# A change to a kernel

A Trainium2 kernel in Tile for eight cores. Each change is traced through the code before it is run; then its result is given, and at the end why.

## The inputs

From the reference program:

~~~python
kernel_name = 'mk_recurrent_d1_jaxref_r8_3e0b0f'
~~~

The reference program's inputs, by name, type and shape, before any split over the cores:

~~~text
L0_attn_x: bfloat16 [8, 512, 128]
L0_attn_Wq: bfloat16 [128, 128]
L0_attn_Wk: bfloat16 [128, 128]
L0_attn_Wv: bfloat16 [128, 128]
L0_attn_Wo: bfloat16 [128, 128]
L0_attn_compressibility: bfloat16 [16, 1, 1]
L0_attn_phase_threshold: bfloat16 [16, 1, 1]
L0_ffn_norm1_w: bfloat16 [128]
L0_ffn_norm2_w: bfloat16 [128]
L0_ffn_wq: bfloat16 [128, 128]
L0_ffn_wk: bfloat16 [128, 128]
L0_ffn_wv: bfloat16 [128, 128]
L0_ffn_wo: bfloat16 [128, 128]
L0_ffn_router_w: bfloat16 [128, 8]
L0_ffn_sh_gate: bfloat16 [128, 256]
L0_ffn_sh_up: bfloat16 [128, 256]
L0_ffn_sh_down: bfloat16 [256, 128]
L0_ffn_e_gate: bfloat16 [8, 128, 256]
L0_ffn_e_up: bfloat16 [8, 128, 256]
L0_ffn_e_down: bfloat16 [8, 256, 128]
~~~

## The kernel

This version passes the check below. Lines that stand in the diff are not repeated here, as marked.

~~~python
import numpy as np
import ml_dtypes
import concourse.bass as bass
import concourse.tile as tile
from concourse import mybir
F32 = mybir.dt.float32
BF = mybir.dt.bfloat16
F16 = mybir.dt.float16
AF = mybir.ActivationFunctionType
OP = mybir.AluOpType
AX = mybir.AxisListType
RSQ8 = 8.0**-0.5
def input_shard_spec():
    return {"L0_attn_x": (("core_a", "core_b", "hbm"), None, None)}
# ... lines 15 to 23 stand in the diff
    selA = np.zeros((16, 4, 128), np.float32)
    for g in range(2):
        for pp in range(128):
            i, b, r = pp // 32, (pp % 32) // 16, pp % 16
            h = 4 * i + 2 * g + b
            if r < 8:
                selA[h, 2 * g, pp] = 1.0
            elif r == 8:
                selA[h, 2 * g + 1, pp] = 1.0
    f32 = np.concatenate([maskB, maskA, oneA, iota, ident], axis=1).astype(np.float32)
# ... lines 34 to 40 stand in the diff
    nc = tc.nc
    out = outs[0]
    cf_np, sA_np, cb_np, sE_np = _consts()
    cf_d = nc.inline_tensor(cf_np, name="consts_f")
    sA_d = nc.inline_tensor(sA_np, name="consts_sa")
    cb_d = nc.inline_tensor(cb_np, name="consts_b")
    sE_d = nc.inline_tensor(sE_np, name="consts_se")
    I = {k[3:]: v[tuple(slice(None) for _ in v.shape)] for k, v in ins.items()}
# ... lines 49 to 61 stand in the diff
        nc.scalar.dma_start(out=cb[:], in_=cb_d[:, :])
        wA = sb("wA", [128, 4, 128], BF)
        small = sb("small", [128, 4], BF)
        nc.scalar.dma_start(out=small[0:16, 2:3], in_=I["attn_compressibility"].rearrange("h a b -> h (a b)"))
        nc.sync.dma_start(out=wA[:, 0, :], in_=I["attn_Wq"][:, :])
        nc.scalar.dma_start(out=small[0:16, 3:4], in_=I["attn_phase_threshold"].rearrange("h a b -> h (a b)"))
        nc.sync.dma_start(out=wA[:, 1, :], in_=I["attn_Wk"][:, :])
        nc.scalar.preload_act_table_set("natural_log_exp_and_others")
        selA = sb("selA", [16, 512])
        nc.sync.dma_start(out=selA[:], in_=sA_d[:, :])
        cf = sb("cf", cf_np.shape)
        nc.sync.dma_start(out=cf[:], in_=cf_d[:, :])
        wB = sb("wB", [128, 4, 128], BF)
        nc.gpsimd.dma_start(out=wA[:, 2, :], in_=I["attn_Wv"][:, :])
        nc.gpsimd.dma_start(out=wB[:, 0, :], in_=I["ffn_wq"][:, :])
        nc.sync.dma_start(out=wB[:, 1, :], in_=I["ffn_wk"][:, :])
        nc.sync.dma_start(out=small[:, 0:1], in_=I["ffn_norm1_w"].unsqueeze(1))
        nc.sync.dma_start(out=wB[:, 2, :], in_=I["ffn_wv"][:, :])
        nc.sync.dma_start(out=wA[:, 3, :], in_=I["attn_Wo"][:, :])
        nc.sync.dma_start(out=wB[:, 3, :], in_=I["ffn_wo"][:, :])
        nc.sync.dma_start(out=small[:, 1:2], in_=I["ffn_norm2_w"].unsqueeze(1))
        rw = sb("rw", [128, 8], BF)
        nc.sync.dma_start(out=rw[:], in_=I["ffn_router_w"][:, :])
        selE = sb("selE", [8, 1024], BF)
        nc.sync.dma_start(out=selE[:], in_=sE_d[:, :])
        gw = sb("gw", [128, 9, 256], BF)
        uw = sb("uw", [128, 9, 256], BF)
        dw = sb("dw", [128, 9, 2, 128], BF)
        nc.sync.dma_start(out=gw[:, 8, :], in_=I["ffn_sh_gate"][:, :])
        nc.sync.dma_start(out=uw[:, 8, :], in_=I["ffn_sh_up"][:, :])
        nc.sync.dma_start(out=dw[:, 8], in_=I["ffn_sh_down"].rearrange("(f p) d -> p f d", p=128))
        for h in range(2):
            es = slice(4 * h, 4 * h + 4)
            nc.sync.dma_start(out=gw[:, es, :], in_=I["ffn_e_gate"][es].rearrange("e d f -> d e f"))
            nc.sync.dma_start(out=uw[:, es, :], in_=I["ffn_e_up"][es].rearrange("e d f -> d e f"))
            nc.sync.dma_start(
# ... lines 98 to 107 stand in the diff
        nc.gpsimd.memset(wqA[:].bitcast(F32), 0.0)
        nc.gpsimd.memset(wkA[:].bitcast(F32), 0.0)
        vA = sb("vA", [128, 16, 2, 96], BF)
        vB = sb("vB", [128, 16, 2, 96], F16)
        for v in (vA, vB):
            nc.gpsimd.memset(v[:, :, :, 16:48].bitcast(F32), 0.0)
            for mh in range(2):
                nc.gpsimd.memset(v[:, :, mh, :].rearrange("p a (m c) -> p a m c", c=48)[:, :, :, 8:16], 1.0)
        st = sb("st", [128, 4, 6])
        mv = sb("mv", [128, 4, 2])
        for t in range(4):
            nc.vector.bn_stats(st[:, t, :], x[:, t, :])
        for t in range(4):
            nc.vector.bn_aggr(mv[:, t, :], st[:, t, :])
        vv = sb("vv", [128, 2, 4])
        nc.vector.tensor_scalar(vv[:, 0, :], mv[:, :, 1], 1e-5, None, op0=OP.add)
        nc.vector.tensor_scalar(vv[:, 1, :], mv[:, :, 1], 1.0 + 1e-6, 1e-11, op0=OP.mult, op1=OP.add)
        lv = sb("lv", [128, 2, 4])
        nc.scalar.activation(lv[:], vv[:], AF.Ln)
        rr = sb("rr", [128, 2, 4])
        nc.scalar.activation(rr[:], lv[:], AF.Exp, scale=-0.5)
        rA, rB = rr[:, 0, :], rr[:, 1, :]
        xn = sb("xn", [128, 4, 128], BF)
        hn = sb("hn", [128, 4, 128])
        xn32 = sb("xn32", [128, 4, 128])
        for t in range(4):
            nc.vector.tensor_scalar(xn[:, t, :], x[:, t, :], mv[:, t, 0:1], rA[:, t : t + 1], op0=OP.subtract, op1=OP.mult)
        sv = sb("sv", [16, 8])
        nc.scalar.activation(sv[:, 0:1], small[0:16, 2:3], AF.Abs)
        nc.scalar.activation(sv[:, 1:2], sv[:, 0:1], AF.Exp, scale=-1.0)
        nc.scalar.activation(sv[:, 2:3], sv[:, 1:2], AF.Ln, bias=1.0)
        nc.vector.tensor_scalar(sv[:, 3:4], small[0:16, 2:3], 0.0, 1e-6, op0=OP.max, op1=OP.add)
        nc.vector.tensor_tensor(sv[:, 4:5], sv[:, 2:3], sv[:, 3:4], op=OP.add)
# ... lines 141 to 453 stand in the diff
                    for f in range(2):
                        nc.tensor.matmul(pu[:, 256 * f : 256 * f + 256], lhsT=uw[:, e, 128 * f : 128 * f + 128], rhs=src, start=True, stop=True)
                    sg = wrk.tile([128, 512], BF, tag="sg", name="sg", bufs=4)
# ... lines 457 to 471 stand in the diff
~~~

## The check

Each version is built for the chip and then run in the instruction-level simulator with its race detector on. The run must end, and the outputs must be finite and agree with the reference within bounds. A version can fail by a data race, a semaphore race, a deadlock, NaN or inf, wrong values, a read of memory that it has not written, or a refusal by the build. The simulator fills memory that was never written with NaN and refuses most reads of bytes that still belong to an earlier tile. Tile gives a tile its slot at its first write; tiles of one tag take their slots in the order in which the code first writes them, while other ready work may be reordered; a deadlock over slots is found when the kernel is built. The race detector takes semaphore waits and drains, with what follows from them, as order. Queue order serves between TensorE's matmuls and transposes, except in the row-tile case below; on another engine it does not order a compute instruction's write after an earlier compute instruction's read, whatever the distance. It also counts as data races, when nothing orders them, two engines on one PSUM bank and 32-partition quadrant, reads included; two matmuls from different row tiles of one tiling mode into one bank and quadrant; and two Pool instructions in which different Q7 cores both read or both write the same 16 partitions, the cores being counted from each operand's start partition. A wait on an engine's compute instruction covers its earlier compute instructions. Most reads of SBUF or PSUM bytes last written under another tensor's name are refused, padding included.

## Change 1, to the kernel above

~~~diff
--- before.py
+++ after.py
@@ -15,9 +15,9 @@
 def _consts():
     p = np.arange(128)
     ident = np.eye(128, dtype=np.float32)
-    negmask = -(p[:, None] <= p[None, :]).astype(np.float32)
+    causal = (p[:, None] <= p[None, :]).astype(np.float32)
     rep = (p % 32) // 8
-    maskB = np.stack([rep % 2, rep // 2], axis=1).astype(np.float32)
+    maskB = np.stack([rep == 2, rep == 1, np.where(p % 32 // 2 == 12, -1.0, 0.0)], axis=1).astype(np.float32)
     maskA = (((p[:, None] % 32) // 16 == np.arange(2)[None, :]) & (p[:, None] % 16 < 8)).astype(np.float32)
     oneA = (((p[:, None] % 32) // 16 == np.arange(2)[None, :]) & (p[:, None] % 16 == 8)).astype(np.float32)
     iota = np.tile(np.arange(8, dtype=np.float32)[None, :], (128, 1))
@@ -34,7 +34,7 @@
     selE = np.zeros((8, 8, 128), np.float32)
     for e in range(8):
         selE[e, e, :] = 1.0
-    bf = np.concatenate([ident, negmask, negmask], axis=1)
+    bf = np.concatenate([ident, causal, causal], axis=1)
     b16 = ml_dtypes.bfloat16
     return f32, selA.reshape(16, 512), bf.astype(b16), selE.reshape(8, 1024).astype(b16)
 def kernel(tc, ins, outs):
@@ -49,13 +49,15 @@
     with (
         tc.sbuf_pool(name="cst", bufs=1) as cst,
         tc.sbuf_pool(name="wrk", bufs=2) as wrk,
-        tc.psum_pool(name="pss", bufs=2) as pss,
-        tc.psum_pool(name="psw", bufs=4) as psw,
+        tc.psum_pool(name="pss", bufs=3) as pss,
+        tc.psum_pool(name="psa", bufs=1) as psa,
     ):
         def sb(name, shape, dt=F32):
             return cst.tile(list(shape), dt, name=name)
-        def pw(shape=(128, 512), dt=F32):
-            return psw.tile(list(shape), dt, tag="w", name="w")
+        def ps2(dt=F32):
+            return pss.tile([128, 2, 512 if dt == F32 else 1024], dt, tag="s", name="s")
+        def bankof(tag, shape=(128, 512), dt=F32):
+            return psa.tile(list(shape), dt, tag=tag, name=tag)
         x = sb("x", [128, 4, 128], BF)
         nc.sync.dma_start(out=x[:], in_=I["attn_x"][0].rearrange("(p t) d -> p t d", t=4))
         cb = sb("cb", cb_np.shape, BF)
@@ -98,10 +100,10 @@
                 out=dw[:, es].rearrange("p e f d -> p (e f) d"),
                 in_=I["ffn_e_down"][es].rearrange("e (f p) d -> p (e f) d", p=128),
             )
-        maskB, maskA, oneA, iota = cf[:, 0:2], cf[:, 2:4], cf[:, 4:6], cf[:, 6:14]
-        identf = cf[:, 14:142]
-        identb, negmask = cb[:, 0:128], cb[:, 128:384]
-        mhalf = sb("mhalf", [128, 4])
+        maskB, oneB, maskA, oneA, iota = cf[:, 0:2], cf[:, 2:3], cf[:, 3:5], cf[:, 5:7], cf[:, 7:15]
+        identf = cf[:, 15:143]
+        identb, causal = cb[:, 0:128], cb[:, 128:384]
+        mhalf = sb("mhalf", [128, 2])
         nc.gpsimd.memset(mhalf[:], -0.5)
         wqA = sb("wqA", [128, 2, 128], BF)
         wkA = sb("wkA", [128, 2, 128], BF)
@@ -141,313 +143,334 @@
         nc.vector.reciprocal(sv[:, 5:6], sv[:, 4:5])
         nc.vector.tensor_scalar(sv[:, 6:7], sv[:, 5:6], RSQ8, None, op0=OP.mult)
         nc.vector.scalar_tensor_tensor(sv[:, 7:8], small[0:16, 3:4], -1.0, sv[:, 5:6], op0=OP.mult, op1=OP.mult)
-        ptw = pw((128, 512), BF)
+        ptw = ps2(BF)
         for n in range(2):
-            nc.tensor.transpose(ptw[:, 128 * n : 128 * n + 128], wA[:, n, :], identb)
+            nc.tensor.transpose(ptw[:, 0, 128 * n : 128 * n + 128], wA[:, n, :], identb)
         for n, dst in enumerate((wqA, wkA)):
-            src = ptw[:, 128 * n : 128 * n + 128].rearrange("p (i g c) -> p g i c", i=4, g=2)
+            src = ptw[:, 0, 128 * n : 128 * n + 128].rearrange("p (i g c) -> p g i c", i=4, g=2)
             for g in range(2):
                 d = dst[:, g, :].rearrange("p (c s) -> p c s", s=16)[:, :, 0:8]
                 nc.scalar.activation(d, src[:, g].rearrange("p i (b d) -> p i b d", b=2), AF.Copy)
-        psc = pw((128, 4))
+        pxt = ps2(BF)
+        for t in range(4):
+            nc.tensor.transpose(pxt[:, 0, 128 * t : 128 * t + 128], xn[:, t, :], identb)
+        xT = sb("xT", [128, 512], BF)
+        nc.scalar.activation(xT[:].rearrange("c (p t) -> c t p", t=4), pxt[:, 0, 0:512].rearrange("c (t p) -> c t p", t=4), AF.Copy)
+        psc = ps2()
         for g in range(2):
-            nc.tensor.matmul(psc[:, 2 * g : 2 * g + 1], lhsT=selA[:, 256 * g : 256 * g + 128], rhs=sv[:, 6:7], start=True, stop=True)
-            nc.tensor.matmul(psc[:, 2 * g + 1 : 2 * g + 2], lhsT=selA[:, 256 * g + 128 : 256 * g + 256], rhs=sv[:, 7:8], start=True, stop=True)
+            nc.tensor.matmul(psc[:, 0, 2 * g : 2 * g + 1], lhsT=selA[:, 256 * g : 256 * g + 128], rhs=sv[:, 6:7], start=True, stop=True)
+            nc.tensor.matmul(psc[:, 0, 2 * g + 1 : 2 * g + 2], lhsT=selA[:, 256 * g + 128 : 256 * g + 256], rhs=sv[:, 7:8], start=True, stop=True)
         sbA = sb("sbA", [128, 4])
-        nc.vector.tensor_copy(sbA[:], psc[:])
+        nc.vector.tensor_copy(sbA[:], psc[:, 0, 0:4])
         nrm = sb("nrm", [128, 2])
         nc.gpsimd.tensor_copy(nrm[:, 0:1], small[:, 0:1])
-        pxt = pw((128, 512), BF)
         for t in range(4):
-            nc.tensor.transpose(pxt[:, 128 * t : 128 * t + 128], xn[:, t, :], identb)
-        xT = sb("xT", [128, 512], BF)
-        nc.scalar.activation(xT[:].rearrange("c (p t) -> c t p", t=4), pxt[:].rearrange("c (t p) -> c t p", t=4), AF.Copy)
-        for t in range(4):
-            nc.vector.tensor_scalar(hn[:, t, :], x[:, t, :], mv[:, t, 0:1], rB[:, t : t + 1], op0=OP.subtract, op1=OP.mult)
+            nc.gpsimd.tensor_scalar(hn[:, t, :], x[:, t, :], mv[:, t, 0:1], rB[:, t : t + 1], op0=OP.subtract, op1=OP.mult)
         qA = sb("qA", [128, 2, 512], BF)
         kA = sb("kA", [128, 4, 512], BF)
         def projA(g):
-            pq = pw()
-            nc.tensor.matmul(pq[:], lhsT=wqA[:, g, :], rhs=xT[:], start=True, stop=True)
-            nc.vector.tensor_scalar(qA[:, g, :], pq[:], sbA[:, 2 * g : 2 * g + 1], sbA[:, 2 * g + 1 : 2 * g + 2], op0=OP.mult, op1=OP.add)
-            pk = pw()
-            nc.tensor.matmul(pk[:], lhsT=wkA[:, g, :], rhs=xT[:], start=True, stop=True)
+            pq = ps2()
+            nc.tensor.matmul(pq[:, 0, :], lhsT=wqA[:, g, :], rhs=xT[:], start=True, stop=True)
+            nc.tensor.matmul(pq[:, 1, :], lhsT=wkA[:, g, :], rhs=xT[:], start=True, stop=True)
+            nc.vector.tensor_scalar(qA[:, g, :], pq[:, 0, :], sbA[:, 2 * g : 2 * g + 1], sbA[:, 2 * g + 1 : 2 * g + 2], op0=OP.mult, op1=OP.add)
             for b in range(2):
                 if b == 0 and g == 0:
-                    nc.scalar.activation(kA[:, 2 * g + b, :], pk[:], AF.Identity, bias=oneA[:, b : b + 1], scale=maskA[:, b : b + 1])
+                    nc.scalar.activation(kA[:, 2 * g + b, :], pq[:, 1, :], AF.Identity, bias=oneA[:, b : b + 1], scale=maskA[:, b : b + 1])
                 else:
-                    nc.vector.tensor_scalar(kA[:, 2 * g + b, :], pk[:], maskA[:, b : b + 1], oneA[:, b : b + 1], op0=OP.mult, op1=OP.add)
-        projA(0)
+                    nc.vector.tensor_scalar(kA[:, 2 * g + b, :], pq[:, 1, :], maskA[:, b : b + 1], oneA[:, b : b + 1], op0=OP.mult, op1=OP.add)
         wvo = sb("wvo", [128, 2, 128], BF)
-        for n in range(2):
-            ptv = pw((128, 128), BF)
-            nc.tensor.transpose(ptv[:], wA[:, 2 + n, :], identb)
-            nc.vector.tensor_copy(wvo[:, n, :], ptv[:])
-        pht = pw()
-        for t in range(4):
-            nc.tensor.transpose(pht[:, 128 * t : 128 * t + 128], hn[:, t, :], identf)
         hT = sb("hT", [128, 512], BF)
         hL = sb("hL", [128, 512], BF)
-        nc.vector.tensor_scalar(hT[:], pht[:], nrm[:, 0:1], None, op0=OP.mult)
-        nc.vector.scalar_tensor_tensor(hL[:], pht[:], nrm[:, 0:1], hT[:], op0=OP.mult, op1=OP.subtract)
         wrep = sb("wrep", [128, 2, 4, 4, 4, 8], BF)
-        for m in range(4):
+        qkB = sb("qkB", [128, 2, 4, 512], BF)
+        def wv_prep():
+            ptv = ps2(BF)
             for n in range(2):
+                nc.tensor.transpose(ptv[:, 0, 128 * n : 128 * n + 128], wA[:, 2 + n, :], identb)
+            nc.vector.tensor_copy(wvo[:].rearrange("p n c -> p (n c)"), ptv[:, 0, 0:256])
+        def h_prep():
+            pht = ps2()
+            for t in range(4):
+                nc.tensor.transpose(pht[:, 0, 128 * t : 128 * t + 128], hn[:, t, :], identf)
+            nc.vector.tensor_scalar(hT[:], pht[:, 0, :], nrm[:, 0:1], None, op0=OP.mult)
+            nc.vector.scalar_tensor_tensor(hL[:], pht[:, 0, :], nrm[:, 0:1], hT[:], op0=OP.mult, op1=OP.subtract)
+        def wrep_prep(n):
+            for m in range(4):
                 src = wB[:, n, :].rearrange("p (i m d) -> p m i d", i=4, m=4)[:, m]
-                nc.gpsimd.tensor_copy(wrep[:, n, m], src.unsqueeze(2).broadcast_to([128, 4, 4, 8]))
+                nc.gpsimd.tensor_copy(wrep[:, n, m, :, 0:3, :], src.unsqueeze(2).broadcast_to([128, 4, 3, 8]))
         def vproj(dst, parts, w):
-            pv = pw()
+            pv = ps2()
             for t in range(4):
                 for n, lhs in enumerate(parts):
-                    nc.tensor.matmul(pv[:, 128 * t : 128 * t + 128], lhsT=lhs[:, 128 * t : 128 * t + 128], rhs=w, start=n == 0, stop=n == len(parts) - 1)
-            src = pv[:].rearrange("p (a h m c) -> p a h m c", a=16, h=2, m=2)
+                    nc.tensor.matmul(pv[:, 0, 128 * t : 128 * t + 128], lhsT=lhs[:, 128 * t : 128 * t + 128], rhs=w, start=n == 0, stop=n == len(parts) - 1)
+            src = pv[:, 0, :].rearrange("p (a h m c) -> p a h m c", a=16, h=2, m=2)
             for mh in range(2):
                 d = dst[:, :, mh, :].rearrange("p a (m c) -> p a m c", c=48)[:, :, :, 0:8]
                 nc.vector.tensor_copy(d, src[:, :, mh])
-        qkB = sb("qkB", [128, 2, 4, 512], BF)
-        def projB(n, m):
-            pq = pw()
-            w = wrep[:, n, m].rearrange("p i r d -> p (i r d)")
-            nc.tensor.matmul(pq[:], lhsT=w, rhs=hT[:], start=True, stop=False)
-            nc.tensor.matmul(pq[:], lhsT=w, rhs=hL[:], start=False, stop=True)
-            hm = wrk.tile([128, 512], BF, tag="hm", name="hm", bufs=3)
-            nc.vector.tensor_scalar(hm[:], pq[:], maskB[:, n : n + 1], None, op0=OP.mult)
-            nc.vector.tensor_tensor(qkB[:, n, m, :], pq[:], hm[:], op=OP.subtract)
+        def projB(m):
+            pq = ps2()
+            for n in range(2):
+                w = wrep[:, n, m].rearrange("p i r d -> p (i r d)")
+                nc.tensor.matmul(pq[:, n, :], lhsT=w, rhs=hT[:], start=True, stop=False)
+                nc.tensor.matmul(pq[:, n, :], lhsT=w, rhs=hL[:], start=False, stop=True)
+            hm = wrk.tile([128, 2, 512], BF, tag="hm", name="hm", bufs=2)
+            nc.vector.tensor_scalar(hm[:, 0, :], pq[:, 0, :], maskB[:, 0:1], None, op0=OP.mult)
+            nc.vector.tensor_scalar(hm[:, 1, :], pq[:, 1, :], maskB[:, 1:2], oneB, op0=OP.mult, op1=OP.add)
+            nc.vector.tensor_tensor(qkB[:, :, m, :], pq[:], hm[:], op=OP.subtract)
         acc = {}
-        def bank(which, mh):
-            if (which, mh) not in acc:
-                acc[which, mh] = pw()
-            return acc[which, mh]
+        def bank(key, tag):
+            if key not in acc:
+                acc[key] = bankof(tag)
+            return acc[key]
         def vsl(v, kt, i, m):
             return v[:, kt * 4 + i, m // 2, 32 * (m % 2) : 32 * (m % 2) + 32]
-        def unitB(m, kt, p):
-            ps = pss.tile([128, 2, 512], F32, tag="s", name="s")
-            for j in range(2):
-                i = 2 * p + j
+        def s_B(hf, m, kt):
+            ps = ps2()
+            for i in (0, 2, 1, 3):
                 r = slice(32 * i, 32 * i + 32)
-                nc.tensor.matmul(ps[:, j, :], lhsT=qkB[r, 1, m, 128 * kt : 128 * kt + 128], rhs=qkB[r, 0, m, :], start=True, stop=True)
-            P = wrk.tile([128, 2, 512], BF, tag="PB", name="PB", bufs=6)
-            nc.scalar.activation(P[:], ps[:], AF.Exp, scale=RSQ8)
-            def av():
-                first, last = (m % 2 == 0 and kt == 0), (m % 2 == 1 and kt == 3)
-                X = bank("B", m // 2)
-                for j in range(2):
-                    i = 2 * p + j
-                    nc.tensor.matmul(X[32 * i : 32 * i + 32, :], lhsT=vsl(vB, kt, i, m), rhs=P[:, j, :], start=first, stop=last, skip_group_check=True)
-            return av
-        def unitA(m, p, kind):
-            g = m // 2
-            n = (512, 512, 256)[kind]
-            ndiag = (128, 256, 128)[kind]
-            pieces = (((0, 0, 0, 512),), ((3, 0, 384, 128), (1, 128, 128, 384)), ((2, 0, 256, 256),))[kind]
-            ps = pss.tile([128, 2, 512], F32, tag="s", name="s")
-            for kt, c, q0, nq in pieces:
+                nc.tensor.matmul(ps[:, i // 2, 256 * (i % 2) : 256 * (i % 2) + 256], lhsT=qkB[r, 1, m, 128 * kt : 128 * kt + 128], rhs=qkB[r, 0, m, 256 * hf : 256 * hf + 256], start=True, stop=True)
+            return ps
+        def act_B(hf, m, kt, ps):
+            P = wrk.tile([128, 4, 256], BF, tag="PB", name="PB", bufs=6)
+            nc.scalar.activation(P[:].rearrange("p a b -> p (a b)"), ps[:].rearrange("p a b -> p (a b)"), AF.Exp, scale=RSQ8)
+            return P
+        def av_B(hf, m, kt, P):
+            first, last = (m % 2 == 0 and kt == 0), (m % 2 == 1 and kt == 3)
+            X = bank(("B", hf), "accB")
+            for i in range(4):
+                nc.tensor.matmul(X[32 * i : 32 * i + 32, 256 * (m // 2) : 256 * (m // 2) + 256], lhsT=vsl(vB, kt, i, m), rhs=P[:, i, :], start=first, stop=last, skip_group_check=True)
+        A_N = (512, 512, 256)
+        A_D = (128, 256, 128)
+        A_P = (((0, 0, 0, 512),), ((3, 0, 384, 128), (1, 128, 128, 384)), ((2, 0, 256, 256),))
+        def s_A(m, p, kind):
+            ps = ps2()
+            for kt, c, q0, nq in A_P[kind]:
                 for j in range(2):
                     i = 2 * p + j
                     r = slice(32 * i, 32 * i + 32)
-                    nc.tensor.matmul(ps[:, j, c : c + nq], lhsT=kA[r, m, 128 * kt : 128 * kt + 128], rhs=qA[r, g, q0 : q0 + nq], start=True, stop=True)
-            T = wrk.tile([128, 2, 512], F32, tag="T", name="T", bufs=6)
-            nc.scalar.activation(T[:, :, 0:n], ps[:, :, 0:n], AF.Tanh)
-            S = wrk.tile([128, 2, 512], F32, tag="S", name="S", bufs=4)
-            sq = nc.vector if kind == 1 and p == 0 else nc.gpsimd
-            sq.tensor_tensor(S[:, :, 0:n], T[:, :, 0:n], T[:, :, 0:n], op=OP.mult)
-            P = wrk.tile([128, 2, 512], BF, tag="PA", name="PA", bufs=8)
-            mk = negmask[:, 0:ndiag].unsqueeze(1).broadcast_to([128, 2, ndiag])
-            nc.vector.scalar_tensor_tensor(P[:, :, 0:ndiag], S[:, :, 0:ndiag], -1.0, mk, op0=OP.add, op1=OP.mult)
-            nc.vector.tensor_scalar(P[:, :, ndiag:n], S[:, :, ndiag:n], -1.0, 1.0, op0=OP.mult, op1=OP.add)
-            def av():
-                X = bank("A", m // 2)
-                for kt, c, q0, nq in pieces:
-                    first = m % 2 == 0 and kt == 0
-                    last = m % 2 == 1 and kt == 2
-                    for j in range(2):
-                        i = 2 * p + j
-                        nc.tensor.matmul(X[32 * i : 32 * i + 32, q0 : q0 + nq], lhsT=vsl(vA, kt, i, m), rhs=P[:, j, c : c + nq], start=first, stop=last, skip_group_check=True)
-            return av
-        def finish(which, mh, Z, eps):
-            X = bank(which, mh)
+                    nc.tensor.matmul(ps[:, j, c : c + nq], lhsT=kA[r, m, 128 * kt : 128 * kt + 128], rhs=qA[r, m // 2, q0 : q0 + nq], start=True, stop=True)
+            return ps
+        def act_A(m, p, kind, ps):
+            n = A_N[kind]
+            T = wrk.tile([128, 2, 512], F32, tag="T", name="T", bufs=12)
+            nc.scalar.activation(T[:, :, 0:n], ps[:, :, 0:n], AF.Sigmoid, scale=2.0)
+            return T
+        def dve_A(m, p, kind, T):
+            n, nd = A_N[kind], A_D[kind]
+            P = wrk.tile([128, 2, 512], BF, tag="PA", name="PA", bufs=12)
+            nc.vector.scalar_tensor_tensor(P[:, :, 0:n], T[:, :, 0:n], -1.0, T[:, :, 0:n], op0=OP.add, op1=OP.mult)
+            mk = causal[:, 0:nd].unsqueeze(1).broadcast_to([128, 2, nd])
+            nc.gpsimd.tensor_tensor(P[:, :, 0:nd], P[:, :, 0:nd], mk, op=OP.mult)
+            return P
+        def av_A(m, p, kind, P):
+            X = bank(("A", m // 2), "accA")
+            for kt, c, q0, nq in A_P[kind]:
+                first = m % 2 == 0 and kt == 0
+                last = m % 2 == 1 and kt == 2
+                for j in range(2):
+                    i = 2 * p + j
+                    nc.tensor.matmul(X[32 * i : 32 * i + 32, q0 : q0 + nq], lhsT=vsl(vA, kt, i, m), rhs=P[:, j, c : c + nq], start=first, stop=last, skip_group_check=True)
+        ZA = sb("ZA", [128, 16, 32], F16)
+        sA = sb("sA", [128, 512])
+        def finish_A(mh):
+            X = bank(("A", mh), "accA")
             TX = wrk.tile([128, 16, 2, 16], F32, tag="TX", name="TX", bufs=2)
             nc.vector.transpose(TX[:].rearrange("p a b c -> p (a b c)"), X[:])
-            den = TX[:, :, :, 8]
-            rc = wrk.tile([128, 16, 2], F32, tag="rc", name="rc", bufs=2)
-            if eps:
-                nc.vector.tensor_scalar(rc[:], den, eps, None, op0=OP.add)
-                den = rc[:]
             rd = wrk.tile([128, 16, 2], F32, tag="rd", name="rd", bufs=2)
-            nc.vector.reciprocal(rd[:], den)
-            zz = Z[:].rearrange("p a (h m d) -> p a h m d", h=2, m=2)[:, :, mh]
+            nc.vector.tensor_scalar(rd[:], TX[:, :, :, 8], -2.5e-7, None, op0=OP.add)
+            nc.vector.reciprocal(rd[:], rd[:])
+            zz = ZA[:].rearrange("p a (h m d) -> p a h m d", h=2, m=2)[:, :, mh]
             nc.vector.tensor_tensor(zz, TX[:, :, :, 0:8], rd[:].unsqueeze(3).broadcast_to([128, 16, 2, 8]), op=OP.mult)
-        ZB = sb("ZB", [128, 16, 32], F16)
-        ZA = sb("ZA", [128, 16, 32], F16)
-        Alist = [("A", m, p, kind) for m in range(4) for p in range(2) for kind in range(3)]
-        Blist = [("B", m, kt, p) for m in range(4) for kt in range(4) for p in range(2)]
-        order = Alist[:3]
-        na, nb = 3, 0
-        while na < len(Alist) or nb < len(Blist):
-            if nb < len(Blist) and (na >= 16 or (na - 3) * 32 > nb * 13):
-                order.append(Blist[nb])
-                nb += 1
-            elif nb < len(Blist) and na >= 16:
-                order.append(Blist[nb])
-                nb += 1
-            else:
-                order.append(Alist[na])
-                na += 1
-        projB(0, 0)
-        projB(1, 0)
-        vproj(vA, (xT,), wvo[:, 0, :])
-        vproj(vB, (hT, hL), wB[:, 2, :])
-        projA(1)
-        extra = {2: (0, 1), 4: (1, 1), 8: (0, 2), 10: (1, 2), 16: (0, 3), 18: (1, 3)}
-        pend = []
-        def flush(n):
-            nonlocal pend
-            for due, f, done in [z for z in pend if z[0] <= n]:
-                f()
-                if done:
-                    done()
-            pend = [z for z in pend if z[0] > n]
-        left = {}
-        for u in order:
-            left[u[0], u[1] // 2] = left.get((u[0], u[1] // 2), 0) + 1
-        def mk_done(w, mh):
-            def d():
-                left[w, mh] -= 1
-                if left[w, mh] == 0:
-                    finish(w, mh, ZB if w == "B" else ZA, 0.0 if w == "B" else 1e-6)
-                    if mh == 1:
-                        (postB if w == "B" else postA)()
-            return d
+        def post_A():
+            ctxA = sb("ctxA", [128, 512], F16)
+            nc.vector.transpose(ctxA[:], ZA[:].rearrange("p a b -> p (a b)"))
+            cv = ctxA[:].rearrange("c (p t) -> c t p", t=4)
+            pa = bankof("accA")
+            for t in range(4):
+                nc.tensor.matmul(pa[:, 128 * t : 128 * t + 128], lhsT=cv[:, t, :], rhs=wvo[:, 1, :], start=True, stop=True)
+            nc.vector.tensor_copy(sA[:], pa[:])
         X2 = sb("X2", [128, 512])
         h2b = sb("h2b", [128, 512], BF)
         xe = sb("xe", [128, 8, 512], BF)
-        sA = sb("sA", [128, 512])
-        def postB():
-            ctxB = sb("ctxB", [128, 512], F16)
-            nc.vector.transpose(ctxB[:], ZB[:].rearrange("p a b -> p (a b)"))
-            px = pw()
-            for t in range(4):
-                nc.tensor.matmul(px[:, 128 * t : 128 * t + 128], lhsT=ctxB[:, 128 * t : 128 * t + 128], rhs=wB[:, 3, :], start=True, stop=True)
-            nc.vector.tensor_tensor(X2[:], px[:], xn32[:].rearrange("p t d -> p (t d)"), op=OP.add)
-            ms = sb("ms", [128, 4])
-            junk = sb("junk", [128, 512])
-            for t in range(4):
+        def chain(hf):
+            def w(name, shape, dt=F32):
+                return wrk.tile(list(shape), dt, tag=name, name=name, bufs=2)
+            hs = slice(256 * hf, 256 * hf + 256)
+            cs = [slice(256 * hf + 128 * t, 256 * hf + 128 * t + 128) for t in range(2)]
+            ctx, X = w("ctxB", [128, 256], F16), bank(("B", hf), "accB")
+            TX = w("TXB", [128, 2, 8, 2, 16])
+            nc.vector.transpose(TX[:].rearrange("p h a b c -> p (h a b c)"), X[:])
+            rd = w("rdB", [128, 2, 8, 2])
+            nc.vector.reciprocal(rd[:], TX[:, :, :, :, 8])
+            Z = w("ZB", [128, 8, 32], F16)
+            for mh in range(2):
+                zz = Z[:].rearrange("p a (h m d) -> p a h m d", h=2, m=2)[:, :, mh]
+                nc.vector.tensor_tensor(zz, TX[:, mh, :, :, 0:8], rd[:, mh].unsqueeze(3).broadcast_to([128, 8, 2, 8]), op=OP.mult)
+            nc.vector.transpose(ctx[:], Z[:].rearrange("p a b -> p (a b)"))
+            yield
+            px = bankof("accA")
+            for t in range(2):
+                nc.tensor.matmul(px[:, 128 * t : 128 * t + 128], lhsT=ctx[:, 128 * t : 128 * t + 128], rhs=wB[:, 3, :], start=True, stop=True)
+            nc.vector.tensor_tensor(X2[:, hs], px[:, 0:256], xn32[:].rearrange("p t d -> p (t d)")[:, hs], op=OP.add)
+            ms, junk, r2 = w("ms", [128, 2]), w("junk", [128, 256]), w("r2", [128, 2])
+            for t in range(2):
+                nc.vector.scalar_tensor_tensor(junk[:, 128 * t : 128 * t + 128], X2[:, cs[t]], 1.0 / 128, X2[:, cs[t]], op0=OP.mult, op1=OP.mult, accum_out=ms[:, t : t + 1])
+            nc.vector.tensor_scalar(ms[:], ms[:], 1e-6, None, op0=OP.add)
+            nc.gpsimd.tensor_tensor(r2[:], ms[:], mhalf[:], op=OP.pow)
+            yield
+            h2, ph2 = w("h2", [128, 256]), bankof("accA")
+            for t in range(2):
                 c = slice(128 * t, 128 * t + 128)
-                nc.vector.scalar_tensor_tensor(junk[:, c], X2[:, c], 1.0 / 128, X2[:, c], op0=OP.mult, op1=OP.mult, accum_out=ms[:, t : t + 1])
-            nc.vector.tensor_scalar(ms[:], ms[:], 1e-6, None, op0=OP.add)
-            r2 = sb("r2", [128, 4])
-            nc.gpsimd.tensor_tensor(r2[:], ms[:], mhalf[:], op=OP.pow)
-            h2 = sb("h2", [128, 512])
-            ph2 = pw()
-            for t in range(4):
-                c = slice(128 * t, 128 * t + 128)
-                nc.vector.tensor_scalar(h2[:, c], X2[:, c], r2[:, t : t + 1], None, op0=OP.mult)
+                nc.vector.tensor_scalar(h2[:, c], X2[:, cs[t]], r2[:, t : t + 1], None, op0=OP.mult)
                 nc.tensor.transpose(ph2[:, c], h2[:, c], identf)
-            h2l = sb("h2l", [128, 512], BF)
-            nc.vector.tensor_scalar(h2b[:], ph2[:], nrm[:, 1:2], None, op0=OP.mult)
-            nc.vector.scalar_tensor_tensor(h2l[:], ph2[:], nrm[:, 1:2], h2b[:], op0=OP.mult, op1=OP.subtract)
-            pl = pw((128, 4, 8))
-            for t in range(4):
-                c = slice(128 * t, 128 * t + 128)
-                nc.tensor.matmul(pl[:, t, :], lhsT=h2b[:, c], rhs=rw[:], start=True, stop=False)
-                nc.tensor.matmul(pl[:, t, :], lhsT=h2l[:, c], rhs=rw[:], start=False, stop=True)
-            lg = sb("lg", [128, 4, 8])
+            h2l = w("h2l", [128, 256], BF)
+            nc.vector.tensor_scalar(h2b[:, hs], ph2[:, 0:256], nrm[:, 1:2], None, op0=OP.mult)
+            nc.vector.scalar_tensor_tensor(h2l[:], ph2[:, 0:256], nrm[:, 1:2], h2b[:, hs], op0=OP.mult, op1=OP.subtract)
+            yield
+            pl = bankof("accA", (128, 2, 8))
+            for t in range(2):
+                nc.tensor.matmul(pl[:, t, :], lhsT=h2b[:, cs[t]], rhs=rw[:], start=True, stop=False)
+                nc.tensor.matmul(pl[:, t, :], lhsT=h2l[:, 128 * t : 128 * t + 128], rhs=rw[:], start=False, stop=True)
+            lg, mx, ix = w("lg", [128, 2, 8]), w("mx", [128, 2, 8]), w("ix", [128, 2, 8], mybir.dt.uint32)
             nc.vector.tensor_copy(lg[:], pl[:])
-            mx = sb("mx", [128, 4, 8])
-            ix = sb("ix", [128, 4, 8], mybir.dt.uint32)
-            for t in range(4):
+            for t in range(2):
                 nc.vector.max(mx[:, t, :], lg[:, t, :])
-            ee = sb("ee", [128, 4, 8])
-            nc.vector.tensor_tensor(ee[:], mx[:], mx[:, :, 0:1].broadcast_to([128, 4, 8]), op=OP.subtract)
-            ex = sb("ex", [128, 4, 8])
-            nc.scalar.activation(ex[:], ee[:], AF.Exp)
-            for t in range(4):
+            ee, th = w("ee", [128, 2, 8]), w("th", [128, 2, 8])
+            nc.vector.tensor_tensor(ee[:], mx[:], mx[:, :, 0:1].broadcast_to([128, 2, 8]), op=OP.subtract)
+            nc.scalar.activation(th[:], ee[:], AF.Tanh, scale=0.5)
+            for t in range(2):
                 nc.vector.max_index(ix[:, t, :], mx[:, t, :], lg[:, t, :])
-            ixf = sb("ixf", [128, 4, 2])
+            ixf = w("ixf", [128, 2, 2])
             nc.vector.tensor_copy(ixf[:], ix[:, :, 0:2])
-            sm = sb("sm", [128, 4])
-            nc.vector.reduce_sum(sm[:], ex[:], axis=AX.X)
-            rs = sb("rs", [128, 4])
-            nc.vector.reciprocal(rs[:], sm[:])
-            dd = sb("dd", [128, 4])
-            nc.vector.scalar_tensor_tensor(dd[:], ex[:, :, 1], -1.0, rs[:], op0=OP.add, op1=OP.mult)
-            e2 = sb("e2", [128, 4])
-            nc.scalar.activation(e2[:], dd[:], AF.Exp)
-            oh = sb("oh", [128, 2, 4, 8])
-            io = iota.unsqueeze(1).broadcast_to([128, 4, 8])
+            oh = w("oh", [128, 2, 2, 8])
+            io = iota.unsqueeze(1).broadcast_to([128, 2, 8])
             for k in range(2):
-                nc.vector.tensor_tensor(oh[:, k], io, ixf[:, :, k : k + 1].broadcast_to([128, 4, 8]), op=OP.is_equal)
-            w12 = sb("w12", [128, 4, 2])
-            den2 = sb("den2", [128, 4])
-            nc.vector.tensor_scalar(den2[:], e2[:], 1.0, None, op0=OP.add)
-            nc.vector.reciprocal(w12[:, :, 0], den2[:])
-            nc.vector.tensor_tensor(w12[:, :, 1], w12[:, :, 0], e2[:], op=OP.mult)
+                nc.vector.tensor_tensor(oh[:, k], io, ixf[:, :, k : k + 1].broadcast_to([128, 2, 8]), op=OP.is_equal)
+            yield
+            om, sm, dd, u = w("om", [128, 2, 8]), w("sm", [128, 2]), w("dd", [128, 2]), w("u", [128, 2])
+            nc.vector.tensor_scalar(om[:], th[:], -1.0, 1.0, op0=OP.mult, op1=OP.add)
+            nc.vector.reciprocal(om[:], om[:])
+            nc.vector.scalar_tensor_tensor(om[:], th[:], 1.0, om[:], op0=OP.add, op1=OP.mult)
+            nc.vector.reduce_sum(sm[:], om[:], axis=AX.X)
+            nc.vector.reciprocal(sm[:], sm[:])
+            nc.vector.scalar_tensor_tensor(dd[:], om[:, :, 1], -1.0, sm[:], op0=OP.add, op1=OP.mult)
+            nc.scalar.activation(u[:], dd[:], AF.Tanh, scale=-0.5)
+            w12 = w("w12", [128, 2, 2])
+            nc.vector.tensor_scalar(w12[:, :, 0], u[:], 0.5, 0.5, op0=OP.mult, op1=OP.add)
+            nc.vector.tensor_scalar(w12[:, :, 1], u[:], -0.5, 0.5, op0=OP.mult, op1=OP.add)
             for k in range(2):
-                nc.vector.tensor_tensor(oh[:, k], oh[:, k], w12[:, :, k : k + 1].broadcast_to([128, 4, 8]), op=OP.mult)
-            cmb = sb("cmb", [128, 4, 8], BF)
+                nc.vector.tensor_tensor(oh[:, k], oh[:, k], w12[:, :, k : k + 1].broadcast_to([128, 2, 8]), op=OP.mult)
+            cmb = w("cmb", [128, 2, 8], BF)
             nc.vector.tensor_tensor(cmb[:], oh[:, 0], oh[:, 1], op=OP.add)
-            pct = pw((128, 512), BF)
-            for t in range(4):
+            yield
+            pct, cT = bankof("accA", (128, 1024), BF), w("cT", [8, 256], BF)
+            for t in range(2):
                 nc.tensor.transpose(pct[0:8, 128 * t : 128 * t + 128], cmb[:, t, :], identb)
-            cT = sb("cT", [8, 512], BF)
-            nc.vector.tensor_copy(cT[:], pct[0:8, :])
-            for e in range(8):
-                pc = pw()
-                nc.tensor.matmul(pc[:], lhsT=selE[:, 128 * e : 128 * e + 128], rhs=cT[:], start=True, stop=True)
-                cbs = wrk.tile([128, 512], BF, tag="cbs", name="cbs", bufs=3)
-                nc.scalar.activation(cbs[:], pc[:], AF.Copy)
-                nc.gpsimd.tensor_tensor(xe[:, e, :], cbs[:], h2b[:], op=OP.mult)
-        def postA():
-            ctxA = sb("ctxA", [128, 512], F16)
-            nc.vector.transpose(ctxA[:], ZA[:].rearrange("p a b -> p (a b)"))
-            cv = ctxA[:].rearrange("c (p t) -> c t p", t=4)
-            pa = pw()
-            for t in range(4):
-                nc.tensor.matmul(pa[:, 128 * t : 128 * t + 128], lhsT=cv[:, t, :], rhs=wvo[:, 1, :], start=True, stop=True)
-            nc.vector.tensor_copy(sA[:], pa[:])
-        for n, u in enumerate(order):
-            av = unitA(*u[1:]) if u[0] == "A" else unitB(*u[1:])
-            pend.append((n + (6 if u[0] == "A" else 2), av, mk_done(u[0], u[1] // 2)))
-            if n in extra:
-                projB(*extra[n])
-            if n == 12:
-                nc.gpsimd.tensor_copy(nrm[:, 1:2], small[:, 1:2])
-                for t in range(4):
-                    nc.gpsimd.tensor_scalar(xn32[:, t, :], x[:, t, :], mv[:, t, 0:1], rA[:, t : t + 1], op0=OP.subtract, op1=OP.mult)
-            flush(n)
-        flush(10**9)
+            nc.vector.tensor_copy(cT[:], pct[0:8, 0:256])
+            for g in range(2):
+                yield
+                pc = ps2()
+                for k in range(4):
+                    e = 4 * g + k
+                    nc.tensor.matmul(pc[:, k // 2, 256 * (k % 2) : 256 * (k % 2) + 256], lhsT=selE[:, 128 * e : 128 * e + 128], rhs=cT[:], start=True, stop=True)
+                pcv = pc[:].rearrange("p a (b n) -> p (a b) n", b=2)
+                nc.vector.tensor_tensor(xe[:, 4 * g : 4 * g + 4, hs], pcv, h2b[:, hs].unsqueeze(1).broadcast_to([128, 4, 256]), op=OP.mult)
+        units = [("A", m, p, kind) for m in range(4) for kind in range(3) for p in range(2)]
+        units += [("B", hf, m, kt) for hf in range(2) for m in range(4) for kt in range(4)]
+        n_A = 24
+        def a_due(n):
+            ready = 12.0 + 0.96 * n + 2.5 * (n > 8) + 2.5 * (n > 14)
+            return int(1 + ((ready - 9.5) / 0.76 if ready < 29 else n_A + (ready - 29) / 0.9))
         every = [sb(f"every{h}", [128, 8, 256], BF) for h in range(2)]
         mine = [sb(f"mine{h}", [128, 256], BF) for h in range(2)]
         eorder = [8] + list(range(8))
         xf = x[:].rearrange("p t d -> p (t d)")
         ov = out.rearrange("r (p t) d -> p r t d", t=4)
-        with tc.collective(replica_groups=[list(range(8))], shared_outs=[every[0][:], every[1][:]], sems=2) as cc:
-            def down(hf, py, hh, e, first, last):
-                for f in range(2):
-                    for tt in range(2):
-                        nc.tensor.matmul(py[:, 128 * tt : 128 * tt + 128], lhsT=hh[:, 256 * f + 128 * tt : 256 * f + 128 * tt + 128], rhs=dw[:, e, f, :], start=first and f == 0 and tt == 0, stop=last and f == 1, skip_group_check=True)
-            def final(hf, py):
-                hs = slice(256 * hf, 256 * hf + 256)
-                fin = wrk.tile([128, 256], F32, tag="fin", name="fin")
-                nc.vector.tensor_tensor(fin[:], py[:], X2[:, hs], op=OP.add)
-                gg = wrk.tile([128, 256], F32, tag="gg", name="gg")
-                nc.scalar.activation(gg[:], fin[:], AF.Silu)
-                nc.vector.tensor_tensor(gg[:], gg[:], sA[:, hs], op=OP.mult)
-                nc.vector.tensor_tensor(mine[hf][:], gg[:], xf[:, hs], op=OP.add)
-                cc.remote_dma_broadcast_einops(every[hf][:], mine[hf][:], remote_sem=cc.sems[hf], repeat="R p f -> S p R f")
-            todo = []
-            k = 0
-            for hf in range(2):
-                hs = slice(256 * hf, 256 * hf + 256)
-                py = pw((128, 256))
-                for n, e in enumerate(eorder):
-                    if k % 3 == 2:
-                        pg, pu = pw(), pw()
-                        pg, pu = pg[:], pu[:]
-                    else:
-                        pr = pss.tile([128, 2, 512], F32, tag="s", name="s")
-                        pg, pu = pr[:, 0, :], pr[:, 1, :]
-                    k += 1
+        with tc.manual_schedule():
+            projA(0)
+            todo = {}
+            def at(step, f, *a):
+                todo.setdefault(step, []).append((f, a))
+            at(0, wrep_prep, 0)
+            at(1, wrep_prep, 1)
+            at(1, wv_prep)
+            at(3, vproj, vA, (xT,), wvo[:, 0, :])
+            at(5, h_prep)
+            at(7, projA, 1)
+            at(9, projB, 0)
+            at(11, vproj, vB, (hT, hL), wB[:, 2, :])
+            at(15, projB, 1)
+            at(27, projB, 2)
+            at(31, projB, 3)
+            def pool_misc():
+                nc.gpsimd.tensor_copy(nrm[:, 1:2], small[:, 1:2])
+                for t in range(4):
+                    nc.gpsimd.tensor_scalar(xn32[:, t, :], x[:, t, :], mv[:, t, 0:1], rA[:, t : t + 1], op0=OP.subtract, op1=OP.mult)
+            at(26, pool_misc)
+            ch = [chain(0), chain(1)]
+            def step_chain(hf):
+                next(ch[hf], None)
+            b1 = n_A + 16
+            for k, s in enumerate((0, 3, 6, 8, 10, 12, 13, 14)):
+                at(b1 + s + 1, step_chain, 0)
+            state = {}
+            dq = []
+            def s_of(n):
+                if n < len(units):
+                    u = units[n]
+                    state[n] = (s_A if u[0] == "A" else s_B)(*u[1:])
+            last_a = max(a_due(n | 1) for n in range(n_A))
+            for n in range(n_A):
+                due = a_due(n | 1)
+                def go(n=n):
+                    av_A(*units[n][1:], state.pop(("P", n)))
+                    if n == 11:
+                        finish_A(0)
+                    if n == 23:
+                        finish_A(1)
+                        post_A()
+                at(due, go)
+            s_of(0)
+            s_of(1)
+            for n in range(len(units)):
+                s_of(n + 2)
+                u = units[n]
+                if u[0] == "A":
+                    T = act_A(*u[1:], state.pop(n))
+                    state["P", n] = dve_A(*u[1:], T)
+                else:
+                    P = act_B(*u[1:], state.pop(n))
+                    at(n + 1, av_B, *u[1:], P)
+                for f, a in todo.pop(n, []):
+                    f(*a)
+            for k in sorted(todo):
+                for f, a in todo[k]:
+                    f(*a)
+            with tc.collective(replica_groups=[list(range(8))], shared_outs=[every[0][:], every[1][:]], sems=2) as cc:
+                def down(hf, py, hh, e, first, last):
+                    for f in range(2):
+                        for tt in range(2):
+                            nc.tensor.matmul(py[:, 128 * tt : 128 * tt + 128], lhsT=hh[:, 256 * f + 128 * tt : 256 * f + 128 * tt + 128], rhs=dw[:, e, f, :], start=first and f == 0 and tt == 0, stop=last and f == 1, skip_group_check=True)
+                def final(hf, py):
+                    hs = slice(256 * hf, 256 * hf + 256)
+                    fin = wrk.tile([128, 256], F32, tag="fin", name="fin")
+                    nc.vector.tensor_tensor(fin[:], py[:, 0:256], X2[:, hs], op=OP.add)
+                    gg = wrk.tile([128, 256], F32, tag="gg", name="gg")
+                    nc.scalar.activation(gg[:], fin[:], AF.Silu)
+                    nc.vector.tensor_tensor(gg[:], gg[:], sA[:, hs], op=OP.mult)
+                    nc.vector.tensor_tensor(mine[hf][:], gg[:], xf[:, hs], op=OP.add)
+                    cc.remote_dma_broadcast_einops(every[hf][:], mine[hf][:], remote_sem=cc.sems[hf], repeat="R p f -> S p R f")
+                pend = []
+                step_chain(1)
+                chain_at = {0: 1, 1: 1, 3: 1, 4: 1, 6: 1, 7: 2, 8: 1}
+                for k in range(18):
+                    hf, n = divmod(k, 9)
+                    e = eorder[n]
+                    hs = slice(256 * hf, 256 * hf + 256)
+                    if n == 0:
+                        py = bankof("accB" if hf == 0 else "accA")
+                    pr = ps2()
+                    pg, pu = pr[:, 0, :], pr[:, 1, :]
                     src = h2b[:, hs] if e == 8 else xe[:, e, hs]
                     for f in range(2):
                         nc.tensor.matmul(pg[:, 256 * f : 256 * f + 256], lhsT=gw[:, e, 128 * f : 128 * f + 128], rhs=h2b[:, hs], start=True, stop=True)
@@ -457,15 +480,17 @@
                     nc.scalar.activation(sg[:], pg, AF.Silu)
                     hh = wrk.tile([128, 512], BF, tag="hh", name="hh", bufs=4)
                     nc.vector.tensor_tensor(hh[:], pu, sg[:], op=OP.mult)
-                    todo.append((down, (hf, py, hh, e, n == 0, n == 8)))
+                    pend.append((down, (hf, py, hh, e, n == 0, n == 8)))
                     if n == 8:
-                        todo.append((final, (hf, py)))
-                    while len(todo) > 2:
-                        f_, a_ = todo.pop(0)
+                        pend.append((final, (hf, py)))
+                    while len(pend) > 2:
+                        f_, a_ = pend.pop(0)
                         f_(*a_)
-            for f_, a_ in todo:
-                f_(*a_)
-            for hf in range(2):
-                cc.wait_inc(cc.sems[hf], 16, acquire=[every[hf][:]])
-                for q in range(2):
-                    (nc.sync, nc.scalar)[q].dma_start(out=ov[:, 4 * q : 4 * q + 4, 2 * hf : 2 * hf + 2, :], in_=every[hf][:, 4 * q : 4 * q + 4, :].rearrange("p r (t d) -> p r t d", t=2))
+                    for _ in range(chain_at.get(k, 0)):
+                        step_chain(1)
+                for f_, a_ in pend:
+                    f_(*a_)
+                for hf in range(2):
+                    cc.wait_inc(cc.sems[hf], 16, acquire=[every[hf][:]])
+                    for q in range(2):
+                        (nc.sync, nc.scalar)[q].dma_start(out=ov[:, 4 * q : 4 * q + 4, 2 * hf : 2 * hf + 2, :], in_=every[hf][:, 4 * q : 4 * q + 4, :].rearrange("p r (t d) -> p r t d", t=2))
~~~

### Trace

1. Hunks in order.
 - Constants: `negmask` becomes positive `causal`. `maskB` grows to three columns.
 - Pools: `pss` goes to 3 buffers and `psw` is replaced by `psa`, with tags `accA` and `accB`.
 - Slices: `cf` is recut, and `mhalf` becomes [128, 2].
 - Body: projections go through `ps2()`. `wrep_prep` writes only `0:3` of the replica axis. `projB` handles q and k together. Scores B are split by query half `hf`. Path A uses Sigmoid instead of Tanh and a square. `postB` becomes the generator `chain`. The order is fixed in `tc.manual_schedule()`.
 - Tail: expert outputs `py` move to `accB` and `accA`, and the collective sits inside the schedule.

2. Constant columns. `f32` concatenates 3+2+2+8+128 = 143 columns. The slices `0:2`, `2:3`, `3:5`, `5:7`, `7:15`, `15:143` match this, so the recut is consistent.

3. PSUM space. An F32 `ps2` tile is 2×512×4 = 4096 bytes, two banks; the BF16 form 2×1024×2 is the same. Three buffers take six banks, and `accA` and `accB` take one each. The total is eight, which is exactly the memory.

4. SBUF growth. T goes from 6 to 12 buffers of 4 KiB (+24), S frees 16, PA adds 8, and `hm` adds 1. The `chain` tiles are small. The large totals (T 48, PA 24, PB 12, plus roughly 75 KiB of constants) stay far under 208 KiB.

5. Do the three `ps2` slots deadlock? At trip n, slots hold scores n and n+1, and `s_of(n + 2)` takes the slot freed by the activation of n-1. Unit n is then read, so a helper such as `projB` gets that slot and drains it before the next `s_of`. First trip: `s_of(0)`, `s_of(1)`, then `s_of(2)` fill three, and unit 0 is read before `wrep_prep`. No cycle appears.

6. Do the PA tiles run out? `a_due(n | 1)` gives 5, 8, 10, 13, 18, 21, 24, 27, 29, 31, 34, 36 for the pairs. At trip 21, units 10 to 21 are live before the due work runs: 12 tiles, 12 buffers. At trip 23, units 12 to 23 are live, again 12. It fits exactly.

7. `accA` and `accB` reuse. `finish_A(0)` runs at step 21, before units 12 and 13 write the next `accA` at 24. `post_A` is at 36, before the first `px` at 44. B half 0 ends its sums at 40. At 41 the pre-registered `step_chain` transposes `accB` before the appended `av_B` of unit 40 writes its successor. In the tail, `step_chain(1)` reads half 1 before `py` is first written in `down`. `chain` has 8 segments and gets 8 or 9 `next` calls, all before the half-1 `py` in `accA`. These close.

8. Arithmetic of A. With s = sigmoid(2x), `(T - 1) * T` is -(1 - tanh²)/4. Numerator and denominator scale alike, and `-2.5e-7` is -1e-6/4. The diagonal multiply by `causal` keeps the sign. Equivalent.

9. `projB` operands: who fills all of `wrep`? The tile is `[128, 2, 4, 4, 4, 8]`, axes p, n, m, i, r, d. The only write is `nc.gpsimd.tensor_copy(wrep[:, n, m, :, 0:3, :], src.unsqueeze(2).broadcast_to([128, 4, 3, 8]))`. For each n, m, i it writes r = 0, 1, 2, which is 24 of 32 columns. The removed line wrote all four replicas.

10. The reader is `w = wrep[:, n, m].rearrange("p i r d -> p (i r d)")`, used as `lhsT`: 128 columns, so columns 24–31, 56–63, 88–95 and 120–127 are included. Could a memset cover them? The printed memsets name `mhalf`, `wqA`, `wkA`, `vA` and `vB`. `wrep` is created by `sb`, a plain `cst.tile`, inside the diff, with no memset after it. The region from its creation to its use is fully printed, so those bytes have no writer.

11. Does anything mask the effect? The stationary columns 24–31 become output partitions 24–31 of `pq`. The masks multiply by 0 or 1 and subtract; for rows 24 and 25 `oneB` adds a constant, which presumes a zero product there. `qkB` then carries those rows into the 32-row contraction of `s_B`, so NaN bytes would spread to every B score. The first such read is `at(9, projB, 0)`, on every schedule.

12. Next place, `s_B`. Order `(0, 2, 1, 3)`, output `ps[:, i // 2, 256 * (i % 2) : ...]`. For i=0, rows 0–31, bank 0, columns 0–255; for i=1, rows 32–63, bank 0, columns 256–511; both on 128 output partitions. Those are different row tiles of one tiling mode in the same bank and quadrants. The Trainium skill's PSUM page says such writes collide and leaves their synchronisation to software. Between them stands only i=2, on the same queue, with no wait. Tile gives these two TensorE instructions queue order only, which does not suffice across row tiles of one tiling mode in one bank and quadrant. The removed code gave each j its own bank. This is a second fault, a data race, first issued at `s_of(24)` in trip 22.

13. Does `s_A` share it? There the bank is j and the row tile is 2p+j, so each bank of one tile sees one row tile; the next tile in the slot comes after the activation's read. It closes. `av_A` and `av_B` contract 128 rows in column tiles, so row tiles do not differ.

14. Weighing. The read of unwritten `wrep` columns in trip 9 is certain and precedes the `s_B` bank conflict of trip 22. NaN would only be its consequence, since the bytes themselves have no writer. The forecast is a failure on a read of never-written memory, with the row-tile race as the next candidate.

Verdict before the run: it reads memory that it has not written, or goes out of bounds (chance of passing: 3 in 100).

### Result

The version read memory that it had not written, or went out of bounds.

~~~text
concourse.bass_interp.WorkerFailure: Worker process crashed during simulation: 1 (exit code 1), 2 (exit code 1), 3 (exit code 1), 4 (exit code 1), 5 (exit code 1), 6 (exit code 1), 7 (exit code 1), 8 (exit code 1)
Worker 1 raised RuntimeError: Attempt to read data for sbuf tensor wrep_225 (id: 40) accessed memory that's partially uninitialized
(The other workers' errors are in this exception's `raised`, and on stderr.)
~~~

## Trying a fix

Steps 9 and 10 found this: `wrep_225` is the tile whose replica 3 nobody writes, read by `projB(0)` on worker 1. The repair must supply zeros, since copied weights would count the high product twice. Step 12's row-tile conflict in `s_B` is mended too.

~~~diff
--- before.py
+++ after.py
@@ -183,4 +183,5 @@
         hL = sb("hL", [128, 512], BF)
         wrep = sb("wrep", [128, 2, 4, 4, 4, 8], BF)
+        nc.gpsimd.memset(wrep[:].rearrange("p n m i r d -> p (n m i) r d")[:, :, 3, :], 0.0)
         qkB = sb("qkB", [128, 2, 4, 512], BF)
         def wv_prep():
@@ -225,9 +226,12 @@
         def vsl(v, kt, i, m):
             return v[:, kt * 4 + i, m // 2, 32 * (m % 2) : 32 * (m % 2) + 32]
-        def s_B(hf, m, kt):
+        def s_B(hf, m, kp):
             ps = ps2()
-            for i in (0, 2, 1, 3):
-                r = slice(32 * i, 32 * i + 32)
-                nc.tensor.matmul(ps[:, i // 2, 256 * (i % 2) : 256 * (i % 2) + 256], lhsT=qkB[r, 1, m, 128 * kt : 128 * kt + 128], rhs=qkB[r, 0, m, 256 * hf : 256 * hf + 256], start=True, stop=True)
+            for t in range(2):
+                kt = 2 * (kp // 2) + t
+                for j in range(2):
+                    i = 2 * (kp % 2) + j
+                    r = slice(32 * i, 32 * i + 32)
+                    nc.tensor.matmul(ps[:, j, 256 * t : 256 * t + 256], lhsT=qkB[r, 1, m, 128 * kt : 128 * kt + 128], rhs=qkB[r, 0, m, 256 * hf : 256 * hf + 256], start=True, stop=True)
             return ps
         def act_B(hf, m, kt, ps):
@@ -235,9 +239,12 @@
             nc.scalar.activation(P[:].rearrange("p a b -> p (a b)"), ps[:].rearrange("p a b -> p (a b)"), AF.Exp, scale=RSQ8)
             return P
-        def av_B(hf, m, kt, P):
-            first, last = (m % 2 == 0 and kt == 0), (m % 2 == 1 and kt == 3)
+        def av_B(hf, m, kp, P):
             X = bank(("B", hf), "accB")
-            for i in range(4):
-                nc.tensor.matmul(X[32 * i : 32 * i + 32, 256 * (m // 2) : 256 * (m // 2) + 256], lhsT=vsl(vB, kt, i, m), rhs=P[:, i, :], start=first, stop=last, skip_group_check=True)
+            for t in range(2):
+                kt = 2 * (kp // 2) + t
+                first, last = (m % 2 == 0 and kt == 0), (m % 2 == 1 and kt == 3)
+                for j in range(2):
+                    i = 2 * (kp % 2) + j
+                    nc.tensor.matmul(X[32 * i : 32 * i + 32, 256 * (m // 2) : 256 * (m // 2) + 256], lhsT=vsl(vB, kt, i, m), rhs=P[:, 2 * j + t, :], start=first, stop=last, skip_group_check=True)
         A_N = (512, 512, 256)
         A_D = (128, 256, 128)
~~~

The memset fills the 8 skipped columns of all 32 groups, so rows 24 to 31 of `pq` are zero and `oneB` meets a zero query. Each `s_B` bank now holds one row tile with two key blocks; `av_B` indexes `P` to match. Four matmuls per unit, 32 units, three `ps2` slots and the accumulation starts at `kt == 0` all stay. No space is added. What remains is a fault in the fixed schedule or the collective tail that the early stop hid. Chance of passing: 77 in 100.

The patched version passed the check.

The run confirms that the patched version passes the check (not run on a chip). The zeros and the regrouping passed together, so neither hunk was tested alone. By the code both cure their faults. A B unit now spans two row tiles instead of four, which gives up that part of the change's spread over row groups. The memset could also stand in `wrep_prep`.

## Why change 1 failed

The deciding rule is the check's: most reads of memory that the version has not written are refused, this matmul's read of `wrep` among them, and the message confirms it. Before the change, the `gpsimd.tensor_copy` broadcast over four replicas protected the full-width `lhsT`.

A chip would give wrong results (not run). Stale SBUF bytes would serve as weights, and their products would pass through `qkB` into every B score; the code settles that path.

The trace in hindsight. The forecast was right, by the true cause: steps 9 and 10, with the count "24 of 32 columns" and the missing memset.

One loose number: step 4 has "roughly 75 KiB of constants", while the printed `sb` tiles add to about 84 KiB. With all the `wrk` tiles, those of `chain` included, the whole comes to about 201 KiB: it fits in 208 KiB, but it is not "far under" it as step 4 says.

Step 12's row-tile conflict was never reported, because no run reached it: the first stopped earlier, and the patched version had already removed it. By the PSUM page it is a fault. The result settles the doubt over an unseen writer of `wrep`.

To carry over. When a change narrows the slice that fills a tile, compare it with every reader of that tile. A matmul that still takes the full width as `lhsT` needs the dropped columns written, here with zeros.
